# A change to a kernel

A Trainium2 kernel in raw Bass. Each change is traced through the code before it is run; then its result is given, and at the end why.

## The inputs

From the reference program:

~~~python
kernel_name = 'mk_xattn_seq_d4_seqx_r8_dd26f0'
~~~

The reference program's inputs, by name, type and shape:

~~~text
x: float32 [16, 64, 128]
ctx_1024: float32 [16, 64, 128]
itok_BxS_0_255: int32 [16, 64]
mask_BxS2_bf1: bool [16, 64]
L0_xattn_sa_in_w: float32 [384, 128]
L0_xattn_sa_in_b: float32 [384]
L0_xattn_sa_out_w: float32 [128, 128]
L0_xattn_sa_out_b: float32 [128]
L0_xattn_ca_q_w: float32 [128, 128]
L0_xattn_ca_q_b: float32 [128]
L0_xattn_ca_k_w: float32 [128, 128]
L0_xattn_ca_k_b: float32 [128]
L0_xattn_ca_v_w: float32 [128, 128]
L0_xattn_ca_v_b: float32 [128]
L0_xattn_ca_o_w: float32 [128, 128]
L0_xattn_ca_o_b: float32 [128]
L0_xattn_ffn_w1: float32 [512, 128]
L0_xattn_ffn_b1: float32 [512]
L0_xattn_ffn_w2: float32 [128, 512]
L0_xattn_ffn_b2: float32 [128]
L0_xattn_ln1_g: float32 [128]
L0_xattn_ln1_b: float32 [128]
L0_xattn_ln2_g: float32 [128]
L0_xattn_ln2_b: float32 [128]
L0_xattn_ln3_g: float32 [128]
L0_xattn_ln3_b: float32 [128]
L1_xattn_W_state: float32 [128, 128]
L1_xattn_b_state: float32 [128]
L1_xattn_W_token: float32 [128, 128]
L1_xattn_b_token: float32 [128]
L1_xattn_W_out: float32 [128, 128]
L1_xattn_b_out: float32 [128]
L1_xattn_W_upd: float32 [256, 128]
L1_xattn_b_upd: float32 [128]
L1_xattn_ln_gamma: float32 [128]
L1_xattn_ln_beta: float32 [128]
L2_xattn_Wq: float32 [128, 128]
L2_xattn_bq: float32 [128]
L2_xattn_Wk: float32 [128, 128]
L2_xattn_bk: float32 [128]
L2_xattn_Wv: float32 [128, 128]
L2_xattn_bv: float32 [128]
L2_xattn_W1: float32 [512, 128]
L2_xattn_b1: float32 [512]
L2_xattn_W2: float32 [128, 512]
L2_xattn_b2: float32 [128]
L2_xattn_ln_g: float32 [128]
L2_xattn_ln_b: float32 [128]
L3_xattn_gamma_q: float32 [128]
L3_xattn_gamma_kv: float32 [128]
L3_xattn_Wq: float32 [128, 128]
L3_xattn_Wk: float32 [128, 128]
L3_xattn_Wv: float32 [128, 128]
L3_xattn_Wo: float32 [128, 128]
~~~

## The kernel

This version passes the check below. Parts that the changes do not touch are left out, as marked.

~~~python
import concourse.bass as bass
from concourse import mybir
from contextlib import ExitStack
B, T, D, H, DH = 16, 64, 128, 16, 8
TOK = B * T
G = 4
GB = B // G
GT = GB * T
NJ = GT // 128
SP_ = H // 2
TERMS = 6
Q_PART = (0, 0, 0, 1, 1, 2)
K_PART = (0, 1, 2, 0, 1, 0)
R_TERMS = TERMS * 16
R_MASK = R_TERMS + 2
R_ALL = R_MASK + 4
STRIDE = 4
K16 = T // STRIDE
F_CHUNKS = 4
EPS = 1e-5
EPS_RMS = 1.1920929e-07
EPS_DEN = 1e-6
SCALE = DH ** -0.5
BIG = 1e30
KEY_BIG = 3e38
CST = 397
MATS = ["ident", "center", "sa_q", "sa_k", "sa_v",
        "ca_q", "ca_k", "ca_v", "l1_q", "l1_k", "l1_v", "sa_o", "ca_o", "l1_updT", "l1_updsT", "l1_outT",
        "l2_q", "l2_k", "l2_v", "l3_q", "l3_k", "l3_v", "l3_o",
        "f_w1_0", "f_w1_1", "f_w1_2", "f_w1_3", "f_w2_0", "f_w2_1", "f_w2_2", "f_w2_3",
        "g_w1_0", "g_w1_1", "g_w1_2", "g_w1_3", "g_w2_0", "g_w2_1", "g_w2_2", "g_w2_3"]
FIRST_MATS = 5
NEXT_MATS = 23
COLS = ["sa_qb", "sa_kb", "ca_qb", "ca_kb", "l1_qb", "l1_kb", "l2_qb", "l2_kb",
# ... lines 35 to 37 left out
ATT = ["sa", "ca", "l1", "l2", "l3"]
S_UNITS = {"sa": NJ * 2, "ca": 1, "l1": NJ * 2, "l2": NJ * 2, "l3": 0}
T_UNITS = {"sa": GB, "ca": 1, "l1": GB, "l2": GB, "l3": GB}
P_SLOTS = 4
STACK = {"sa": 0, "l1": 1, "l2": 0, "l3": 1}
V_BASE = {"sa": 0, "ca": 1, "l1": 0, "l2": 2, "l3": 0}
VALUES = {"sa": 0, "ca": 1, "l1": 0, "l2": 1, "l3": 0}
V_BEFORE = {"l1": "sa", "l3": "l1"}
WC_OF = {"sa": 0, "ca": 1, "l1_upd": 2, "l1_res": 3, "f": 4, "l1": 8}
ROW_OF = {"sa": 0, "ca": 1, "f": 2, "l1": 3, "l2": 4}
X_OF = {"x0": 0, "x1": 1, "x2": 0, "x3": 1, "x4": 0, "x5": 1, "x6": 0}
X_FROM = {"x1": "sa", "x2": "ca", "x3": "f", "x4": "l1", "x5": "l2"}
X_IN = {"sa": "x0", "ca": "x1", "f": "x2", "l1": "x3", "l2": "x4", "g": "x5", "l3": "x6"}
X_OUT = {"sa": "x1", "ca": "x2", "f": "x3", "l1": "x4", "l2": "x5"}
OWN = {"q": ["q_parts"], "m": ["m_row"], "av": ["divide"], "flip": ["attT"], "z": ["scale"], "flip_x": ["ln"],
       "h": ["gelu"], "y": ["x6"], "ms": ["floor"], "out": ["fin"]}
TURNS = {"s": ["max"], "k": ["k_parts"], "v": ["v_even", "v_odd"], "ctx_rows": ["ctx_normed"],
         "weights": ["weights_kept"]}
def timetable():
    jobs, tail = {}, {}
    def add(engine, cost, step, name="", g=0, i=0, after=()):
        jobs[step, name, g, i] = (engine, cost, [k if len(k) == 4 else k + (0,) * (4 - len(k)) for k in after])
        return (step, name, g, i)
# ... lines 61 to 64 left out
    def load(name):
        return ("load", name, 0, 0)
# ... lines 67 to 136 left out
    for g in groups:
        k = load("x")
        def attention(name, k):
# ... lines 140 to 164 left out
            for i in range(T_UNITS[name]):
                t = add("pe", {"ca": 1.7, "l2": .7, "l3": .7}.get(name, .45), "t", name, g, i, after=stacked)
                p = add("act", .5, "exp", name, g, i, after=[t] + ([band, cms] if name == "sa" else []))
                if name == "l3":
                    p = add("dve", .6, "square", name, g, i, after=[p])
                avs.append(add("pe", .9, "av", name, g, i, after=[p, ("v_even", name, g)]
                               + ([("v_odd", name, g)] if name != "ca" else []) + (avs[-1:] or floored)))
            k = add("dve", .6, "divide", name, g, after=avs)
            k = add("pe", .45, "flip", name, g, after=[k])
            return add("act", .3, "attT", name, g, after=[k])
        def norm(name, k):
            k = add("pe", 2.6 if name == "f" else 1.3, "z", name, g, after=[k, ("weights_kept", "", 0, 1), ("weights_kept", "", 0, 3)])
            k = add("act", .4, "var", name, g, after=[k])
            k = add("pool", .4, "rstd", name, g, after=[k])
            k = add("dve", .35, "scale", name, g, after=[k])
            k = add("pe", .45, "flip_x", name, g, after=[k])
            return add("act", .5, "ln", name, g, after=[k] + ([("k", "ca", 0)] if name == "sa" else []))
        def hidden(name, k):
            for i in range(2):
                h = add("pe", .9, "h", name, g, i, after=[k])
                k = add("act", .8, "gelu", name, g, i, after=[h] + (
                    [("k_low", "l2", gg) for gg in groups] + [("ctx_normed", "", gg) for gg in groups]
                    + [("kc_rows", ""), ("k_rows", "", 0, 1)] if name == "f" else [("k_low", "l3", g)]))
            return k
# ... lines 189 to 201 left out
    for k, (_, _, after) in jobs.items():
        for x in after:
            users.setdefault(x, []).append(k)
    def way(k):
        if k not in tail:
            tail[k] = jobs[k][1] + HOP + max([way(u) for u in users.get(k, [])], default=0)
        return tail[k]
# ... lines 209 to 211 left out
    while waiting:
# ... lines 213 to 240 left out
        engine, cost, _ = jobs[k]
# ... lines 242 to 247 left out
        ready.remove(k)
        ready |= {u for u in users.get(k, []) if u in waiting and all(x in end for x in jobs[u][2])}
        if k[0] in TURNS:
            turns.append(k)
# ... lines 252 to 254 left out
HOP, DMA_HOP, LEAD, TABLE_LOAD = .2, 2., 10., 1.3
ORDER = timetable()
SEEN = {}
NTH = {}
for k_ in ORDER:
    SEEN[k_[0]] = NTH[k_] = SEEN.get(k_[0], 0) + 1
TURN = [k_ for k_ in ORDER if k_[0] in TURNS]
T_ORDER = [k_ for k_ in ORDER if k_[0] == "t"]
L3_ORDER = [k_ for k_ in T_ORDER if k_[1] == "l3"]
def nth(step, name="", g=0, i=0):
    return NTH[step, name, g, i]
def nth_all(step, name=""):
    return max(n for k, n in NTH.items() if k[:2] == (step, name))
def nth_of_layer(step, name, g, i=0):
    return sum(k[:2] == (step, name) and n <= NTH[step, name, g, i] for k, n in NTH.items())
def readers(key):
    return [(r, NTH[(r,) + key[1:]]) for r in {**OWN, **TURNS}[key[0]] if (r,) + key[1:] in NTH]
def own_before(step, name, g, i=0):
    mine = [k for k in ORDER if k[0] in OWN and k[2] == g and not (k[0] == "av" and k[3])]
    n = mine.index((step, name, g, i))
    if not n:
        return []
    k = mine[n - 1]
    return readers(k) if k[0] != "av" else [("divide", NTH["divide", k[1], g, 0])]
def turn(step, name, g, i=0):
    n = TURN.index((step, name, g, i))
    return n % 2, (readers(TURN[n - 2]) if n >= 2 else [])
def build(nc, a, out):
    F, BF = mybir.dt.float32, mybir.dt.bfloat16
    ALU, ACT, AX = mybir.AluOpType, mybir.ActivationFunctionType, mybir.AxisListType
    ctx = ExitStack()
    with ctx:
        def sb(name, shape, dt=F):
            return ctx.enter_context(nc.sbuf_tensor(f"{name}_sb", shape, dt))
        sems = {}
        def sem(name):
            if name not in sems:
                sems[name] = ctx.enter_context(nc.semaphore(name))
            return sems[name]
        W = sb("W", [128, len(MATS), 128])
        V = sb("V", [128, len(COLS)])
        def mat(n):
            return W[:, MATS.index(n), :]
        def col(n):
            return V[:, COLS.index(n):COLS.index(n) + 1]
# ... lines 300 to 302 left out
        k_full = hid[:, 0, :].rearrange("p (g n) -> p g n", g=G)
        k_rest = hid[:, 1, :].rearrange("p (g n) -> p g n", g=G)
# ... lines 305 to 307 left out
        q_rest = sb("q_rest", [128, G, GT])
        q_part = sb("q_part", [128, 3, G, GT], BF)
        kc_part = sb("kc_part", [128, 3, B * K16], BF)
        k_part = sb("k_part", [128, 3, TOK], BF)
        attT = q_full
        att = q_rest[:, :, :].rearrange("p g (j d) -> p g j d", j=NJ)
        fin = q_full
        q_stack = sb("q_stack", [128, G, SP_, GT], BF)
        k_stack = [sb(f"k_stack{i}", [128, SP_, 2, TOK], BF) for i in range(2)]
        kc_stack = sb("kc_stack", [128, SP_, 2, K16 * B], BF)
# ... lines 318 to 320 left out
        probs = sb("probs", [128, P_SLOTS, SP_ * T])
# ... lines 322 to 326 left out
        m_col = sb("m_col", [128, G, NJ, SP_, 2])
        m_part = sb("m_part", [128, G, NJ, 2, 2, SP_], BF)
        m_row = sb("m_row", [32, G, GT], BF)
        rden = sb("rden", [128, G, NJ, H])
        var = sb("var", [128, G, NJ])
        vare = sb("vare", [128, G, NJ])
        rstd = sb("rstd", [128, G, NJ])
        half = sb("half", [128, 8])
        WC = sb("WC", [128, 9, 128])
        rows = sb("rows", [1, 5, 128])
        ones_row = sb("ones_row", [1, 128])
        ones_col = sb("ones_col", [128, 1])
# ... lines 339 to 347 left out
        cms = sb("cms", [128, B // 2])
        cmse = sb("cmse", [128, B // 2])
        crs = sb("crs", [128, B // 2])
        floor = sb("floor", [128, G, NJ])
        bank = [ctx.enter_context(nc.psum_tensor(f"bank{g}", [128, 512], F)) for g in range(G)]
        s_bank = [ctx.enter_context(nc.psum_tensor(f"s_bank{i}", [128, 512], F)) for i in range(2)]
        t_bank = [ctx.enter_context(nc.psum_tensor(f"t_bank{i}", [128, 512], F)) for i in range(2)]
        def X(x):
            return x_buf[X_OF[x]]
        def tok(g):
            return slice(g * GT, (g + 1) * GT)
        def keys(stack, rows_, s, b):
            return stack[0:rows_, s, :, :].rearrange("p e n -> p (e n)").rearrange("p (x b) -> p x b", b=B)[:, :, b]
        def stacked_k(eng, name):
            n = TERMS * 2 + (2 if name == "l1" else 0)
            eng.wait_ge(sem(f"{name}_k_stacked"), 16 * n)
        def paired(name, side, t, g, x):
            if side == "q":
                return q_part[:, t, g, :], x
            if name == "ca":
                return kc_part[:, t, :], x
            return (k_part[:, t, :].rearrange("p (k b) -> p b k", b=B)[:, g * GB:(g + 1) * GB],
                    x.rearrange("p (b k) -> p b k", b=GB))
# ... lines 371 to 401 left out
            def k_rows(i):
                sp.wait_ge(sem("const_ready"), 5)
                if i:
                    sp.wait_ge(sem("k_zero"), nth_all("k_zero"))
                else:
                    sp.wait_ge(sem("k_zero_first"), 2)
                    sp.dma_start(q_stack[R_TERMS:R_MASK, :, :, :].rearrange("r g s n -> r (g s) n"),
                                 q_ones[:].unsqueeze(1).to_broadcast([2, G * SP_, GT])
                                 ).then_inc(sem("q_ones_stacked"), 16)
                sp.dma_start(k_stack[i][R_MASK:R_ALL, :, :, :].rearrange("r s e n -> r s (e n)"),
                             k_ones.rearrange("r e n -> r (e n)").unsqueeze(1).to_broadcast([4, SP_, 2 * TOK])
                             ).then_inc(sem(f"k_rows{i}"), 16)
            def kc_rows():
                sp.wait_ge(sem("kc_zero"), nth("kc_zero"))
                sp.wait_ge(sem("const_ready"), 5)
                for e in range(2):
                    sp.dma_start(kc_stack[R_MASK:R_ALL, :, e, :],
                                 k_ones[:, e, 0:B * K16].unsqueeze(1).to_broadcast([4, SP_, B * K16])
                                 ).then_inc(sem("kc_rows"), 16)
            def km_stack():
                sp.wait_ge(sem("key_mask"), nth("key_mask"))
                sp.wait_ge(sem("k_zero"), nth_all("k_zero"))
                for e in range(2):
                    sp.dma_start(k_stack[1][R_TERMS + e:R_TERMS + e + 1, :, e, :],
                                 km[:].unsqueeze(1).to_broadcast([1, SP_, TOK])).then_inc(sem("l1_k_stacked"), 16)
            def q_to_stack(name, g):
                sp.wait_ge(sem("q_low"), nth("q_low", name, g))
                if name != "sa":
                    before = ATT[ATT.index(name) - 1]
                    sp.wait_ge(sem("t"), nth("t", before, g, T_UNITS[before] - 1))
                for t in range(TERMS):
                    sp.dma_start(q_stack[16 * t:16 * t + 16, g, :, :], q_part[:, Q_PART[t], g, :]
                                 ).then_inc(sem(f"q_stacked{g}"), 16)
# ... lines 435 to 454 left out
        def _(pe):
            def take(step, name, g, i=0):
                for reader, n in own_before(step, name, g, i):
                    pe.wait_ge(sem(reader), n)
                return bank[g]
            def take_turn(step, name, g, i=0):
                which, before = turn(step, name, g, i)
                for reader, n in before:
                    pe.wait_ge(sem(reader), n)
                return s_bank[which]
            def mm(o, l, r, start=True, stop=True):
                return pe.matmul(o, l, r, start=start, stop=stop)
            def x_ready(name, g):
                x = X_IN[name]
                if x == "x0":
                    pe.wait_ge(sem("x_loaded"), 16)
                elif x == "x6":
                    pe.wait_ge(sem("x6"), nth("x6", "g", g))
                else:
                    pe.wait_ge(sem("ln"), nth("ln", X_FROM[x], g))
# ... lines 475 to 535 left out
            def values_ca(g):
                o = take_turn("v", "ca", g)
                pe.wait_ge(sem("w2_loaded"), 16)
                pe.wait_ge(sem("ctx_rep"), 1)
                for i in range(GB):
                    b = g * GB + i
                    for pi in range(2):
                        rows_ = ctx_rep[:, b, pi, :, :, :].rearrange("p a e k -> p (a e k)")
                        w = mat("ca_v").rearrange("p (a c n) -> p a c n", a=4, c=2)[:, :, pi, :]
                        c = (i * 2 + pi) * 64
                        last = mm(o[:, c:c + 64].rearrange("p (a n) -> p a n", a=4), rows_, w)
                last.then_inc(sem("v"), 1)
# ... lines 548 to 579 left out
            def max_rows(name, g):
                o = take("m", name, g)[0:32, 0:GT // 2].bitcast(BF)
                pe.wait_ge(sem("max_parts"), nth("max_parts", name, g))
                pe.wait_ge(sem("const_ready"), 5)
                for j in range(NJ):
                    last = pe.transpose(o[:, j * 128:(j + 1) * 128],
                                        m_part[:, g, j, :, :, :].rearrange("p a e s -> p (a e s)"), identb[:, :])
                last.then_inc(sem("m"), 1)
            def scores_t(name, g, i):
                u = T_ORDER.index(("t", name, g, i))
                if i == 0:
                    if name == "l3":
                        pe.wait_ge(sem(f"q_stacked{g}"), 16 * TERMS * (ATT.index(name) + 1))
                        stacked_k(pe, name)
                        pe.wait_ge(sem("band"), 1)
                    else:
                        pe.wait_ge(sem(f"m_stacked{g}"), 16 * (ATT.index(name) + 1))
                        pe.wait_ge(sem("q_ones_stacked"), 16)
                        if name == "ca":
                            pe.wait_ge(sem("kc_rows"), 32)
                        else:
                            pe.wait_ge(sem(f"k_rows{STACK[name]}"), 16)
                if u >= 2:
                    pe.wait_ge(sem("exp"), nth(*("exp",) + T_ORDER[u - 2][1:]))
                o = t_bank[u % 2]
                if name == "ca":
                    for ii in range(GB):
                        b = g * GB + ii
                        for s in range(SP_):
                            c, k = 32 * (s // 2), ii * 128 + (s % 2) * 64
                            last = mm(o[c:c + 32, k:k + 64], keys(kc_stack, R_ALL, s, b),
                                      q_stack[0:R_ALL, g, s, ii * T:(ii + 1) * T])
                    last.then_inc(sem("t"), 1)
                    return
                b = g * GB + i
                r = R_TERMS if name == "l3" else R_ALL
                masked = name in ("l2", "l3")
                if masked:
                    m = causal[:, 1, :] if name == "l2" else band[:, b * T:(b + 1) * T]
                    mm(o[:, :].rearrange("p (s q) -> p s q", s=SP_), two_i[:, :],
                       m.unsqueeze(1).to_broadcast([64, SP_, 64]))
                for s in range(SP_):
                    last = pe.matmul(o[:, s * T:(s + 1) * T], keys(k_stack[STACK[name]], r, s, b),
                                     q_stack[0:r, g, s, i * T:(i + 1) * T],
                                     start=not masked, stop=True, skip_group_check=masked)
                last.then_inc(sem("t"), 1)
            def attend(name, g, i):
                u = T_ORDER.index(("t", name, g, i))
                if i == 0:
                    take("av", name, g)
                    pe.wait_ge(sem("v_even"), nth("v_even", name, g))
                    if name != "ca":
                        pe.wait_ge(sem("v_odd"), nth("v_odd", name, g))
                    pe.wait_ge(sem("v_base"), nth("v_base", i=V_BASE[name]))
                if name == "l3":
                    pe.wait_ge(sem("square"), nth("square", name, g, i))
                else:
                    pe.wait_ge(sem("exp"), nth("exp", name, g, i))
                ve = v_ext[VALUES[name]]
                for ii in range(GB) if name == "ca" else (i,):
                    b = g * GB + ii
                    c = 64 * (ii % 2)
                    o = bank[g][c:c + 64, (ii // 2) * 144:(ii // 2) * 144 + 144]
                    if name == "ca":
                        for pi in range(2):
                            last = mm(o.rearrange("p (a c n) -> p a c n", a=4, c=2)[:, :, pi, :],
                                      probs[:, u % P_SLOTS, ii * 128 + pi * 64:ii * 128 + pi * 64 + 64],
                                      ve[:, b, :, :, :].rearrange("p s e n -> p (s e n)")[:, pi * 72:pi * 72 + 72]
                                      .rearrange("p (a n) -> p a n", a=4))
                    else:
                        for s in range(SP_):
                            last = mm(o[:, s * 18:s * 18 + 18], probs[:, u % P_SLOTS, s * T:(s + 1) * T],
                                      ve[:, b, s, :, :].rearrange("p e n -> p (e n)"))
                last.then_inc(sem("av"), 1)
            def flip(step, name, g, signal):
                o = take(step, name, g)
                pe.wait_ge(sem(signal), nth(signal, name, g))
                for j in range(NJ):
                    last = pe.transpose(o[:, j * 128:(j + 1) * 128], att[:, g, j, :], mat("ident"))
                last.then_inc(sem(step), 1)
            def centred(name, g):
# ... lines 661 to 667 left out
                for j in range(NJ):
# ... lines 669 to 673 left out
                        for c in range(F_CHUNKS):
                            last = mm(o, hid[:, c, t], WC[:, WC_OF["f"] + c, :], start=False, stop=c == F_CHUNKS - 1)
                    else:
                        w = mat("center") if name == "l2" else WC[:, WC_OF[name], :]
                        last = mm(o, attT[:, g, j * 128:(j + 1) * 128], w, start=False)
                last.then_inc(sem("z"), 1)
            def hidden(name, g, i):
                x_ready(name, g)
                o = take("h", name, g, i)
                for c in range(2):
                    last = mm(o[:, c * GT:(c + 1) * GT], mat(f"{name}_w1_{2 * i + c}"), X(X_IN[name])[:, tok(g)])
                last.then_inc(sem("h"), 1)
            for step, name, g, i in ORDER:
# ... lines 687 to 700 left out
                elif step == "q":
# ... lines 702 to 705 left out
                    o = take("q", name, g)
                    mm(o[:, 0:GT], mat(f"{name}_q"), X(X_IN[name])[:, tok(g)]).then_inc(sem("q"), 1)
                elif step == "s":
                    scores(name, g, i)
# ... lines 710 to 712 left out
                    scores_t(name, g, i)
                elif step == "av":
                    attend(name, g, i)
                elif step == "flip":
                    flip("flip", name, g, "divide")
                elif step == "z":
                    centred(name, g)
# ... lines 720 to 730 left out
                elif step == "ms":
                    o = take("ms", name, g)
                    pe.wait_ge(sem("x_sq"), nth("x_sq", name, g))
                    for j in range(NJ):
                        last = mm(o[:, j:j + 1], k_full[:, g, j * 128:(j + 1) * 128], ones_col[:, :])
                    last.then_inc(sem("ms"), 1)
                elif step == "out":
                    o = take("out", "", g)
# ... lines 739 to 745 left out
        def _(act):
# ... lines 747 to 773 left out
            def value_half(name, g):
                act.wait_ge(sem("v"), nth("v", name, g))
                act.wait_ge(sem("v_base"), nth("v_base", i=V_BASE[name]))
                if name in V_BEFORE:
                    act.wait_ge(sem("av"), nth_all("av", V_BEFORE[name]))
                src = s_bank[turn("v", name, g)[0]][64:128, 0:256].rearrange("p (c d) -> p c d", d=DH)
                dst = v_ext[VALUES[name]][64:128, g * GB:(g + 1) * GB, :, :, :].rearrange("p b s e n -> p (b s) e n")
                act.activation(dst[:, :, 1, 0:DH], src, ACT.Copy).then_inc(sem("v_odd"), 1)
# ... lines 782 to 791 left out
                    act.wait_ge(sem("av"), nth(*("av",) + T_ORDER[u - P_SLOTS][1:]))
# ... lines 793 to 798 left out
            for step, name, g, i in ORDER:
# ... lines 800 to 833 left out
                    act.wait_ge(sem("flip"), nth("flip", name, g))
# ... lines 835 to 841 left out
                elif step == "ln":
# ... lines 843 to 845 left out
                    act.activation(X(X_OUT[name])[:, tok(g)], bank[g][:, 0:GT], ACT.Identity,
                                   bias=col(f"{name}_lb"), scale=col(f"{name}_lg")).then_inc(sem("ln"), 1)
                elif step == "gelu":
                    act.wait_ge(sem("h"), nth("h", name, g, i))
                    if name == "f" and i == 0:
                        act.wait_ge(sem("k_low"), nth_all("k_low", "l2"))
                        act.wait_ge(sem("ctx_rows"), nth_all("ctx_rows"))
                        act.wait_ge(sem("kc_rows"), 32)
# ... lines 854 to 860 left out
                    last.then_inc(sem("gelu"), 1)
                elif step == "x_sq":
                    act.wait_ge(sem("x6"), nth("x6", "g", g))
                    act.activation(k_full[:, g, :], X("x6")[:, tok(g)], ACT.Square, scale=D ** -0.5
                                   ).then_inc(sem("x_sq"), 1)
                elif step == "fin":
                    act.wait_ge(sem("out"), nth("out", "", g))
                    act.activation(fin[:, g, :], bank[g][:, 0:GT], ACT.Copy).then_inc(sem("fin"), 1)
        @block.vector
        def _(dve):
            def weights_kept(i):
                dve.wait_ge(sem("weights"), nth("weights", i=i))
                o = s_bank[turn("weights", "", 0, i)[0]]
                if i < 2:
                    last = dve.tensor_copy(WC[:, 4 * i:4 * i + 4, :].rearrange("p a n -> p (a n)"), o[:, :])
                elif i == 2:
                    dve.tensor_copy(WC[:, 8, :], o[:, 0:128])
                    last = dve.tensor_copy(rows[:, 4, :], o[0:1, 128:256])
                else:
                    last = dve.tensor_copy(rows[:, 0:4, :].rearrange("p a n -> p (a n)"), o[0:1, :])
                last.then_inc(sem("weights_kept"), 1)
# ... lines 882 to 890 left out
                                      ).then_inc(sem("v_even"), 1)
                    return
                if name in V_BEFORE:
                    dve.wait_ge(sem("av"), nth_all("av", V_BEFORE[name]))
                src = o[0:64, 0:256].rearrange("p (c d) -> p c d", d=DH)
                dst = v_ext[VALUES[name]][0:64, g * GB:(g + 1) * GB, :, :, :].rearrange("p b s e n -> p (b s) e n")
                dve.tensor_copy(dst[:, :, 0, 0:DH], src).then_inc(sem("v_even"), 1)
            def key_mask():
                dve.wait_ge(sem("km_loaded"), 16)
                dve.tensor_scalar(km[:].rearrange("p (k b) -> p b k", b=B),
                                  km_u8[:].rearrange("p (b k) -> p b k", b=B), -1.0, KEY_BIG, ALU.add, ALU.mult
                                  ).then_inc(sem("key_mask"), 1)
            def band_mask():
                dve.wait_ge(sem("idx_loaded"), 16)
                dve.tensor_scalar(dist, idx, cst[0:64, 386:387], None, ALU.subtract).then_inc(sem("distance"), 1)
                dve.wait_ge(sem("distance"), 1)
                dve.tensor_tensor(dist, dist, dist, ALU.mult).then_inc(sem("distance"), 1)
                dve.wait_ge(sem("distance"), 2)
                dve.tensor_scalar(band[:], dist, 1.0, -BIG, ALU.is_gt, ALU.mult).then_inc(sem("band"), 1)
            def maxima(name, g, i):
                dve.wait_ge(sem("s"), nth("s", name, g, i))
                if name == "ca":
                    o, w = m_col[:, g, :, :, :].rearrange("p j s e -> p (j s e)"), K16
                else:
                    o, w = m_col[:, g, i // 2, 4 * (i % 2):4 * (i % 2) + 4, :].rearrange("p s e -> p (s e)"), T
                dve.tensor_reduce(o, s_bank[turn("s", name, g, i)[0]][:, :].rearrange("p (c k) -> p c k", k=w),
                                  AX.X, ALU.max).then_inc(sem("max"), 1)
            def max_parts(name, g):
                dve.wait_ge(sem("max"), max(nth("max", name, g, i) for i in range(S_UNITS[name])))
                src = m_col[:, g, :, :, :].rearrange("p j s e -> p j e s")
                dve.tensor_scalar(m_part[:, g, :, 0, :, :], src, -1.0, None, ALU.mult).then_inc(sem("max_hi"), 1)
                dve.wait_ge(sem("max_hi"), nth("max_parts", name, g))
                dve.tensor_tensor(m_part[:, g, :, 1, :, :], src, m_part[:, g, :, 0, :, :], ALU.add
                                  ).then_inc(sem("max_parts"), 1)
            def divide(name, g):
                src = bank[g][:, 0:NJ * 144].rearrange("p (h n) -> p h n", n=DH + 1)
                rd = rden[:, g, :, :].rearrange("p j h -> p (j h)")
                dve.wait_ge(sem("av"), nth("av", name, g, T_UNITS[name] - 1))
                den = src[:, :, DH]
                if name == "l3":
                    dve.wait_ge(sem("floor"), nth("floor", name, g))
                    dve.tensor_tensor(rden[:, g, :, :], den.rearrange("p (j h) -> p j h", j=NJ),
                                      floor[:, g, :].unsqueeze(2).to_broadcast([128, NJ, H]),
                                      ALU.max).then_inc(sem("den_floored"), 1)
                    dve.wait_ge(sem("den_floored"), nth_of_layer("divide", name, g))
                    den = rd
                dve.reciprocal(rd, den).then_inc(sem("rden"), 1)
                dve.wait_ge(sem("rden"), nth("divide", name, g))
                dve.tensor_tensor(att[:, g, :, :].rearrange("p j (h n) -> p (j h) n", n=DH), src[:, :, 0:DH],
                                  rd.unsqueeze(2).to_broadcast([128, NJ * H, DH]), ALU.mult
                                  ).then_inc(sem("divide"), 1)
            dve.memset(k_stack[0][:, 0:4, :, :].bitcast(F), 0.0).then_inc(sem("k_zero_first"), 1)
            dve.memset(ones_row[:], 1.0)
            dve.memset(ones_col[:], 1.0)
            dve.memset(q_ones[:], 1.0).then_inc(sem("const_ready"), 1)
            for step, name, g, i in ORDER:
# ... lines 947 to 971 left out
                                      ).then_inc(sem("k_rest"), 1)
                elif step == "k_mid":
                    dve.wait_ge(sem("k_rest"), nth("k_rest", name, g))
# ... lines 975 to 996 left out
                elif step == "q_rest":
                    dve.wait_ge(sem("q_parts"), nth("q_parts", name, g))
                    dve.tensor_tensor(q_rest[:, g, :], q_full[:, g, :], q_part[:, 0, g, :], ALU.subtract
                                      ).then_inc(sem("q_rest"), 1)
                elif step == "q_mid":
                    dve.wait_ge(sem("q_rest"), nth("q_rest", name, g))
                    dve.tensor_copy(q_part[:, 1, g, :], q_rest[:, g, :]).then_inc(sem("q_mid"), 1)
                elif step == "q_low":
                    dve.wait_ge(sem("q_mid"), nth("q_mid", name, g))
# ... lines 1006 to 1008 left out
                    maxima(name, g, i)
                elif step == "max_parts":
                    max_parts(name, g)
                elif step == "divide":
                    divide(name, g)
                elif step == "scale":
                    dve.wait_ge(sem("rstd"), nth("rstd", name, g))
                    dve.tensor_tensor(att[:, g, :, :], bank[g][:, 0:GT].rearrange("p (j d) -> p j d", j=NJ),
                                      rstd[:, g, :].unsqueeze(2).to_broadcast([128, NJ, 128]), ALU.mult
                                      ).then_inc(sem("scale"), 1)
                elif step == "x6":
                    dve.wait_ge(sem("y"), nth("y", "g", g))
                    dve.scalar_tensor_tensor(X("x6")[:, tok(g)], bank[g][:, 0:GT], col("g_b2"), X("x5")[:, tok(g)],
                                             ALU.add, ALU.add).then_inc(sem("x6"), 1)
                elif step == "floor":
                    dve.wait_ge(sem("ms"), nth("ms", name, g))
                    dve.tensor_scalar(floor[:, g, :], bank[g][:, 0:NJ], EPS_DEN / SCALE ** 2,
                                      EPS_RMS * EPS_DEN / SCALE ** 2, ALU.mult, ALU.add).then_inc(sem("floor"), 1)
                elif step == "square":
                    u = T_ORDER.index(("t", name, g, i))
                    n = L3_ORDER.index(("t", name, g, i))
                    dve.wait_ge(sem("exp"), nth("exp", name, g, i))
                    dve.wait_ge(sem("av"), nth(*("av",) + T_ORDER[u - P_SLOTS][1:]))
                    dve.tensor_tensor(probs[:, u % P_SLOTS, :], relu[:, n % 2, :], relu[:, n % 2, :], ALU.mult
                                      ).then_inc(sem("square"), 1)
        @block.gpsimd
        def _(pool):
            def v_base(i):
# ... lines 1037 to 1039 left out
                if i == 1:
                    flat = v_ext[1][:, :, :, :, :].rearrange("p b s e n -> p (b s e) n")
                    pool.tensor_copy(flat[:, :, DH].rearrange("p (c a) -> p c a", a=8),
                                     e_mask.unsqueeze(1).to_broadcast([128, 2 * B, 8])).then_inc(sem("v_base"), 1)
                    return
                if i == 2:
                    pool.wait_ge(sem("av"), nth_all("av", "ca"))
# ... lines 1047 to 1093 left out
def kernel(**inp):
    import numpy as np
    import concourse.bacc as bacc
    from concourse.bass_utils import run_bass_kernel_spmd
    def arr(n):
        return np.asarray(inp[n])
    def by_feature(w):
        return w.reshape(w.shape[:-1] + (SP_, 2, DH)).swapaxes(-3, -2).swapaxes(-2, -1).reshape(w.shape)
    L0, L1, L2, L3 = "L0_xattn_", "L1_xattn_", "L2_xattn_", "L3_xattn_"
    sa_w, sa_b = arr(L0 + "sa_in_w"), arr(L0 + "sa_in_b")
    upd, tokw = arr(L1 + "W_upd"), arr(L1 + "W_token")
    f1, f2 = arr(L0 + "ffn_w1").T, arr(L0 + "ffn_w2")
    g1, g2 = arr(L2 + "W1").T, arr(L2 + "W2").T
    m = {
# ... lines 1108 to 1110 left out
        "ca_q": by_feature(arr(L0 + "ca_q_w").T), "ca_k": by_feature(arr(L0 + "ca_k_w").T),
        "ca_v": arr(L0 + "ca_v_w").T,
        "l1_q": by_feature(arr(L1 + "W_state")), "l1_k": by_feature(tokw), "l1_v": tokw,
        "sa_o": arr(L0 + "sa_out_w"), "ca_o": arr(L0 + "ca_o_w"),
        "l1_updT": upd[D:].T, "l1_updsT": upd[:D].T, "l1_outT": arr(L1 + "W_out").T,
        "l2_q": by_feature(arr(L2 + "Wq").T), "l2_k": by_feature(arr(L2 + "Wk").T), "l2_v": arr(L2 + "Wv").T,
        "l3_q": by_feature(arr(L3 + "Wq").T), "l3_k": by_feature(arr(L3 + "Wk").T), "l3_v": arr(L3 + "Wv").T,
        "l3_o": arr(L3 + "Wo").T,
    }
    for c in range(F_CHUNKS):
        s = slice(c * D, (c + 1) * D)
        m[f"f_w1_{c}"], m[f"f_w2_{c}"] = f1[:, s], f2[:, s]
        m[f"g_w1_{c}"], m[f"g_w2_{c}"] = g1[:, s], g2[s, :]
    v = {
        "sa_qb": by_feature(sa_b[0:D]), "sa_kb": by_feature(sa_b[D:2 * D]), "sa_vb": sa_b[2 * D:],
        "ca_qb": by_feature(arr(L0 + "ca_q_b")), "ca_kb": by_feature(arr(L0 + "ca_k_b")),
        "l1_qb": by_feature(arr(L1 + "b_state")), "l1_kb": by_feature(arr(L1 + "b_token")),
        "l2_qb": by_feature(arr(L2 + "bq")), "l2_kb": by_feature(arr(L2 + "bk")),
        "sa_ob": arr(L0 + "sa_out_b"), "ca_vb": arr(L0 + "ca_v_b"), "ca_ob": arr(L0 + "ca_o_b"),
        "f_b2": arr(L0 + "ffn_b2"), "l1_tb": arr(L1 + "b_token"), "l1_ob": arr(L1 + "b_out"),
        "l1_ub": arr(L1 + "b_upd"), "l2_vb": arr(L2 + "bv"), "g_b2": arr(L2 + "b2"),
        "sa_lg": arr(L0 + "ln1_g"), "sa_lb": arr(L0 + "ln1_b"), "ca_lg": arr(L0 + "ln2_g"), "ca_lb": arr(L0 + "ln2_b"),
        "f_lg": arr(L0 + "ln3_g"), "f_lb": arr(L0 + "ln3_b"), "l1_lg": arr(L1 + "ln_gamma"),
# ... lines 1134 to 1151 left out
    a = {n: nc.dram_tensor(f"in_{n}", x.shape, mybir.dt.from_np(x.dtype), kind="ExternalInput").ap()
         for n, x in arrays.items()}
    out = nc.dram_tensor("out", (TOK, D), mybir.dt.float32, kind="ExternalOutput").ap()
# ... lines 1155 to 1158 left out
~~~

## The check

Each version is built for the chip and then run in the instruction-level simulator with its race detector on. The run must end, and the outputs must be finite and agree with the reference within bounds. A version can fail by a data race, a semaphore race, a deadlock, NaN or inf, wrong values, a read of memory that it has not written, or a refusal by the build. The simulator fills memory that was never written with NaN and refuses most reads of bytes that still belong to an earlier tile.

## Change 1, to the kernel above

~~~diff
--- before.py
+++ after.py
@@ -26,7 +26,7 @@
 CST = 397
 MATS = ["ident", "center", "sa_q", "sa_k", "sa_v",
         "ca_q", "ca_k", "ca_v", "l1_q", "l1_k", "l1_v", "sa_o", "ca_o", "l1_updT", "l1_updsT", "l1_outT",
-        "l2_q", "l2_k", "l2_v", "l3_q", "l3_k", "l3_v", "l3_o",
+        "l2_q", "l2_k", "l2_v", "l3_q", "l3_k", "l3_v", "l3_o", "center_att",
         "f_w1_0", "f_w1_1", "f_w1_2", "f_w1_3", "f_w2_0", "f_w2_1", "f_w2_2", "f_w2_3",
         "g_w1_0", "g_w1_1", "g_w1_2", "g_w1_3", "g_w2_0", "g_w2_1", "g_w2_2", "g_w2_3"]
 FIRST_MATS = 5
@@ -167,10 +167,12 @@
                 p = add("act", .5, "exp", name, g, i, after=[t] + ([band, cms] if name == "sa" else []))
                 if name == "l3":
                     p = add("dve", .6, "square", name, g, i, after=[p])
-                avs.append(add("pe", .9, "av", name, g, i, after=[p, ("v_even", name, g)]
-                               + ([("v_odd", name, g)] if name != "ca" else []) + (avs[-1:] or floored)))
-            k = add("dve", .6, "divide", name, g, after=avs)
-            k = add("pe", .45, "flip", name, g, after=[k])
+                avs.append(add("pe", .9 if name == "ca" else .5, "av", name, g, i, after=[p, ("v_even", name, g)]
+                               + ([("v_odd", name, g)] if name != "ca" else []) + (avs[-1:] or floored)
+                               + ([("divide", name, g, 0)] if i == 2 else [])))
+                if i != 2 and i != 0 or name == "ca":
+                    k = add("dve", .6, "divide", name, g, i // 2, after=avs[-2:])
+            k = add("pe", .45 if name == "ca" else .8, "flip", name, g, after=[k])
             return add("act", .3, "attT", name, g, after=[k])
         def norm(name, k):
             k = add("pe", 2.6 if name == "f" else 1.3, "z", name, g, after=[k, ("weights_kept", "", 0, 1), ("weights_kept", "", 0, 3)])
@@ -263,6 +265,8 @@
 L3_ORDER = [k_ for k_ in T_ORDER if k_[1] == "l3"]
 def nth(step, name="", g=0, i=0):
     return NTH[step, name, g, i]
+def nth_last(step, name, g):
+    return max(n for k, n in NTH.items() if k[:3] == (step, name, g))
 def nth_all(step, name=""):
     return max(n for k, n in NTH.items() if k[:2] == (step, name))
 def nth_of_layer(step, name, g, i=0):
@@ -275,7 +279,7 @@
     if not n:
         return []
     k = mine[n - 1]
-    return readers(k) if k[0] != "av" else [("divide", NTH["divide", k[1], g, 0])]
+    return readers(k) if k[0] != "av" else [("divide", nth_last("divide", k[1], g))]
 def turn(step, name, g, i=0):
     n = TURN.index((step, name, g, i))
     return n % 2, (readers(TURN[n - 2]) if n >= 2 else [])
@@ -311,6 +315,7 @@
         k_part = sb("k_part", [128, 3, TOK], BF)
         attT = q_full
         att = q_rest[:, :, :].rearrange("p g (j d) -> p g j d", j=NJ)
+        att_b = q_rest[:, :, :].rearrange("p g (b d) -> p g b d", b=GB)
         fin = q_full
         q_stack = sb("q_stack", [128, G, SP_, GT], BF)
         k_stack = [sb(f"k_stack{i}", [128, SP_, 2, TOK], BF) for i in range(2)]
@@ -327,7 +332,7 @@
         m_col = sb("m_col", [128, G, NJ, SP_, 2])
         m_part = sb("m_part", [128, G, NJ, 2, 2, SP_], BF)
         m_row = sb("m_row", [32, G, GT], BF)
-        rden = sb("rden", [128, G, NJ, H])
+        rden = sb("rden", [128, G, GB, SP_])
         var = sb("var", [128, G, NJ])
         vare = sb("vare", [128, G, NJ])
         rstd = sb("rstd", [128, G, NJ])
@@ -348,7 +353,7 @@
         cms = sb("cms", [128, B // 2])
         cmse = sb("cmse", [128, B // 2])
         crs = sb("crs", [128, B // 2])
-        floor = sb("floor", [128, G, NJ])
+        floor = sb("floor", [128, G, GB])
         bank = [ctx.enter_context(nc.psum_tensor(f"bank{g}", [128, 512], F)) for g in range(G)]
         s_bank = [ctx.enter_context(nc.psum_tensor(f"s_bank{i}", [128, 512], F)) for i in range(2)]
         t_bank = [ctx.enter_context(nc.psum_tensor(f"t_bank{i}", [128, 512], F)) for i in range(2)]
@@ -636,21 +641,32 @@
                 else:
                     pe.wait_ge(sem("exp"), nth("exp", name, g, i))
                 ve = v_ext[VALUES[name]]
-                for ii in range(GB) if name == "ca" else (i,):
-                    b = g * GB + ii
-                    c = 64 * (ii % 2)
-                    o = bank[g][c:c + 64, (ii // 2) * 144:(ii // 2) * 144 + 144]
-                    if name == "ca":
+                if name == "ca":
+                    for ii in range(GB):
+                        c = 64 * (ii % 2)
+                        o = bank[g][c:c + 64, (ii // 2) * 144:(ii // 2) * 144 + 144]
                         for pi in range(2):
                             last = mm(o.rearrange("p (a c n) -> p a c n", a=4, c=2)[:, :, pi, :],
                                       probs[:, u % P_SLOTS, ii * 128 + pi * 64:ii * 128 + pi * 64 + 64],
-                                      ve[:, b, :, :, :].rearrange("p s e n -> p (s e n)")[:, pi * 72:pi * 72 + 72]
-                                      .rearrange("p (a n) -> p a n", a=4))
-                    else:
-                        for s in range(SP_):
-                            last = mm(o[:, s * 18:s * 18 + 18], probs[:, u % P_SLOTS, s * T:(s + 1) * T],
-                                      ve[:, b, s, :, :].rearrange("p e n -> p (e n)"))
+                                      ve[:, g * GB + ii, :, :, :].rearrange("p s e n -> p (s e n)")
+                                      [:, pi * 72:pi * 72 + 72].rearrange("p (a n) -> p a n", a=4))
+                else:
+                    if i == 2:
+                        pe.wait_ge(sem("divide"), nth("divide", name, g, 0))
+                    b = g * GB + i
+                    for a in range(4):
+                        o = i % 2 * 144 + a * 36
+                        last = mm(bank[g][:, o:o + 36], probs[:, u % P_SLOTS, a * 128:(a + 1) * 128],
+                                  ve[:, b, 2 * a:2 * a + 2, :, :].rearrange("p s e n -> p (s e n)"))
                 last.then_inc(sem("av"), 1)
+            def flip_att(name, g):
+                o = take("flip", name, g)
+                pe.wait_ge(sem("divide"), nth_last("divide", name, g))
+                for i in range(GB):
+                    for c in range(2):
+                        h = slice(64 * c, 64 * c + 64)
+                        last = mm(o[h, i * T:(i + 1) * T], att_b[h, g, i, :], mat("ident")[h, h])
+                last.then_inc(sem("flip"), 1)
             def flip(step, name, g, signal):
                 o = take(step, name, g)
                 pe.wait_ge(sem(signal), nth(signal, name, g))
@@ -674,7 +690,7 @@
                         for c in range(F_CHUNKS):
                             last = mm(o, hid[:, c, t], WC[:, WC_OF["f"] + c, :], start=False, stop=c == F_CHUNKS - 1)
                     else:
-                        w = mat("center") if name == "l2" else WC[:, WC_OF[name], :]
+                        w = mat("center_att") if name == "l2" else WC[:, WC_OF[name], :]
                         last = mm(o, attT[:, g, j * 128:(j + 1) * 128], w, start=False)
                 last.then_inc(sem("z"), 1)
             def hidden(name, g, i):
@@ -713,6 +729,8 @@
                     scores_t(name, g, i)
                 elif step == "av":
                     attend(name, g, i)
+                elif step == "flip" and name != "ca":
+                    flip_att(name, g)
                 elif step == "flip":
                     flip("flip", name, g, "divide")
                 elif step == "z":
@@ -731,8 +749,9 @@
                 elif step == "ms":
                     o = take("ms", name, g)
                     pe.wait_ge(sem("x_sq"), nth("x_sq", name, g))
-                    for j in range(NJ):
-                        last = mm(o[:, j:j + 1], k_full[:, g, j * 128:(j + 1) * 128], ones_col[:, :])
+                    for n in range(GB):
+                        sq = (k_full if n < 2 else k_rest)[:, g, n % 2 * 128:n % 2 * 128 + 128]
+                        last = mm(o[:, n:n + 1], sq, ones_col[:, :])
                     last.then_inc(sem("ms"), 1)
                 elif step == "out":
                     o = take("out", "", g)
@@ -861,8 +880,12 @@
                     last.then_inc(sem("gelu"), 1)
                 elif step == "x_sq":
                     act.wait_ge(sem("x6"), nth("x6", "g", g))
-                    act.activation(k_full[:, g, :], X("x6")[:, tok(g)], ACT.Square, scale=D ** -0.5
-                                   ).then_inc(sem("x_sq"), 1)
+                    for n, sq in enumerate((k_full, k_rest)):
+                        x = X("x6")[:, g * GT + n * 128:g * GT + n * 128 + 128].rearrange("p (b q) -> p b q", b=2)
+                        last = act.activation(sq[:, g, :].rearrange("p (b c q) -> p b c q", b=2, c=2),
+                                              x.unsqueeze(2).to_broadcast([128, 2, 2, T]), ACT.Square,
+                                              scale=D ** -0.5)
+                    last.then_inc(sem("x_sq"), 1)
                 elif step == "fin":
                     act.wait_ge(sem("out"), nth("out", "", g))
                     act.activation(fin[:, g, :], bank[g][:, 0:GT], ACT.Copy).then_inc(sem("fin"), 1)
@@ -922,23 +945,40 @@
                 dve.wait_ge(sem("max_hi"), nth("max_parts", name, g))
                 dve.tensor_tensor(m_part[:, g, :, 1, :, :], src, m_part[:, g, :, 0, :, :], ALU.add
                                   ).then_inc(sem("max_parts"), 1)
-            def divide(name, g):
+            def divide_ca(g):
                 src = bank[g][:, 0:NJ * 144].rearrange("p (h n) -> p h n", n=DH + 1)
-                rd = rden[:, g, :, :].rearrange("p j h -> p (j h)")
-                dve.wait_ge(sem("av"), nth("av", name, g, T_UNITS[name] - 1))
-                den = src[:, :, DH]
-                if name == "l3":
-                    dve.wait_ge(sem("floor"), nth("floor", name, g))
-                    dve.tensor_tensor(rden[:, g, :, :], den.rearrange("p (j h) -> p j h", j=NJ),
-                                      floor[:, g, :].unsqueeze(2).to_broadcast([128, NJ, H]),
-                                      ALU.max).then_inc(sem("den_floored"), 1)
-                    dve.wait_ge(sem("den_floored"), nth_of_layer("divide", name, g))
-                    den = rd
-                dve.reciprocal(rd, den).then_inc(sem("rden"), 1)
-                dve.wait_ge(sem("rden"), nth("divide", name, g))
+                rd = rden[:, g, :, :].rearrange("p b h -> p (b h)")
+                dve.wait_ge(sem("av"), nth("av", "ca", g))
+                dve.reciprocal(rd, src[:, :, DH]).then_inc(sem("rden"), 1)
+                dve.wait_ge(sem("rden"), nth("divide", "ca", g))
                 dve.tensor_tensor(att[:, g, :, :].rearrange("p j (h n) -> p (j h) n", n=DH), src[:, :, 0:DH],
                                   rd.unsqueeze(2).to_broadcast([128, NJ * H, DH]), ALU.mult
                                   ).then_inc(sem("divide"), 1)
+            def divide(name, g, i):
+                src = bank[g][:, 0:288].rearrange("p (x c m) -> p x c m", x=8, c=2)
+                rd = rden[:, g, 2 * i:2 * i + 2, :].rearrange("p b h -> p (b h)")
+                dve.wait_ge(sem("av"), max(nth("av", name, g, 2 * i), nth("av", name, g, 2 * i + 1)))
+                den = src[:, :, 0, DH::DH + 1]
+                if name == "l3":
+                    dve.wait_ge(sem("floor"), nth("floor", name, g))
+                    dve.tensor_tensor(rd.rearrange("p (b a e) -> p b a e", b=2, e=2),
+                                      den.rearrange("p (b a) e -> p b a e", b=2),
+                                      floor[:, g, 2 * i:2 * i + 2].unsqueeze(2).unsqueeze(3).to_broadcast([128, 2, 4, 2]),
+                                      ALU.max).then_inc(sem("den_floored"), 1)
+                    dve.wait_ge(sem("den_floored"), nth_of_layer("divide", name, g, i))
+                    dve.reciprocal(rd, rd).then_inc(sem("rden"), 1)
+                else:
+                    dve.reciprocal(rd.rearrange("p (x e) -> p x e", e=2), den).then_inc(sem("rden"), 1)
+                dve.wait_ge(sem("rden"), nth("divide", name, g, i))
+                for c in range(2):
+                    h = slice(64 * c, 64 * c + 64)
+                    for e in range(2):
+                        last = dve.tensor_tensor(
+                            att_b[h, g, 2 * i:2 * i + 2, :].rearrange("p b (a e n) -> p (b a) e n", a=4, e=2)[:, :, e, :],
+                            src[h, :, c, e * (DH + 1):e * (DH + 1) + DH],
+                            rd[h, :].rearrange("p (x e) -> p x e", e=2)[:, :, e].unsqueeze(2).to_broadcast([64, 8, DH]),
+                            ALU.mult)
+                last.then_inc(sem("divide"), 1)
             dve.memset(k_stack[0][:, 0:4, :, :].bitcast(F), 0.0).then_inc(sem("k_zero_first"), 1)
             dve.memset(ones_row[:], 1.0)
             dve.memset(ones_col[:], 1.0)
@@ -1009,8 +1049,10 @@
                     maxima(name, g, i)
                 elif step == "max_parts":
                     max_parts(name, g)
+                elif step == "divide" and name == "ca":
+                    divide_ca(g)
                 elif step == "divide":
-                    divide(name, g)
+                    divide(name, g, i)
                 elif step == "scale":
                     dve.wait_ge(sem("rstd"), nth("rstd", name, g))
                     dve.tensor_tensor(att[:, g, :, :], bank[g][:, 0:GT].rearrange("p (j d) -> p j d", j=NJ),
@@ -1022,7 +1064,7 @@
                                              ALU.add, ALU.add).then_inc(sem("x6"), 1)
                 elif step == "floor":
                     dve.wait_ge(sem("ms"), nth("ms", name, g))
-                    dve.tensor_scalar(floor[:, g, :], bank[g][:, 0:NJ], EPS_DEN / SCALE ** 2,
+                    dve.tensor_scalar(floor[:, g, :], bank[g][:, 0:GB], EPS_DEN / SCALE ** 2,
                                       EPS_RMS * EPS_DEN / SCALE ** 2, ALU.mult, ALU.add).then_inc(sem("floor"), 1)
                 elif step == "square":
                     u = T_ORDER.index(("t", name, g, i))
@@ -1099,6 +1141,8 @@
         return np.asarray(inp[n])
     def by_feature(w):
         return w.reshape(w.shape[:-1] + (SP_, 2, DH)).swapaxes(-3, -2).swapaxes(-2, -1).reshape(w.shape)
+    def att_order(w):
+        return w.reshape(w.shape[:-1] + (4, 2, 2 * DH)).swapaxes(-3, -2).reshape(w.shape)
     L0, L1, L2, L3 = "L0_xattn_", "L1_xattn_", "L2_xattn_", "L3_xattn_"
     sa_w, sa_b = arr(L0 + "sa_in_w"), arr(L0 + "sa_in_b")
     upd, tokw = arr(L1 + "W_upd"), arr(L1 + "W_token")
@@ -1111,23 +1155,24 @@
         "ca_q": by_feature(arr(L0 + "ca_q_w").T), "ca_k": by_feature(arr(L0 + "ca_k_w").T),
         "ca_v": arr(L0 + "ca_v_w").T,
         "l1_q": by_feature(arr(L1 + "W_state")), "l1_k": by_feature(tokw), "l1_v": tokw,
-        "sa_o": arr(L0 + "sa_out_w"), "ca_o": arr(L0 + "ca_o_w"),
-        "l1_updT": upd[D:].T, "l1_updsT": upd[:D].T, "l1_outT": arr(L1 + "W_out").T,
+        "sa_o": att_order(arr(L0 + "sa_out_w")), "ca_o": arr(L0 + "ca_o_w"),
+        "l1_updT": upd[D:].T, "l1_updsT": upd[:D].T, "l1_outT": att_order(arr(L1 + "W_out").T),
         "l2_q": by_feature(arr(L2 + "Wq").T), "l2_k": by_feature(arr(L2 + "Wk").T), "l2_v": arr(L2 + "Wv").T,
         "l3_q": by_feature(arr(L3 + "Wq").T), "l3_k": by_feature(arr(L3 + "Wk").T), "l3_v": arr(L3 + "Wv").T,
-        "l3_o": arr(L3 + "Wo").T,
+        "l3_o": att_order(arr(L3 + "Wo")).T,
+        "center_att": att_order(np.eye(D, dtype=np.float32) - np.float32(1 / D)).T,
     }
     for c in range(F_CHUNKS):
         s = slice(c * D, (c + 1) * D)
         m[f"f_w1_{c}"], m[f"f_w2_{c}"] = f1[:, s], f2[:, s]
         m[f"g_w1_{c}"], m[f"g_w2_{c}"] = g1[:, s], g2[s, :]
     v = {
-        "sa_qb": by_feature(sa_b[0:D]), "sa_kb": by_feature(sa_b[D:2 * D]), "sa_vb": sa_b[2 * D:],
+        "sa_qb": by_feature(sa_b[0:D]), "sa_kb": by_feature(sa_b[D:2 * D]), "sa_vb": att_order(sa_b[2 * D:]),
         "ca_qb": by_feature(arr(L0 + "ca_q_b")), "ca_kb": by_feature(arr(L0 + "ca_k_b")),
         "l1_qb": by_feature(arr(L1 + "b_state")), "l1_kb": by_feature(arr(L1 + "b_token")),
         "l2_qb": by_feature(arr(L2 + "bq")), "l2_kb": by_feature(arr(L2 + "bk")),
         "sa_ob": arr(L0 + "sa_out_b"), "ca_vb": arr(L0 + "ca_v_b"), "ca_ob": arr(L0 + "ca_o_b"),
-        "f_b2": arr(L0 + "ffn_b2"), "l1_tb": arr(L1 + "b_token"), "l1_ob": arr(L1 + "b_out"),
+        "f_b2": arr(L0 + "ffn_b2"), "l1_tb": att_order(arr(L1 + "b_token")), "l1_ob": arr(L1 + "b_out"),
         "l1_ub": arr(L1 + "b_upd"), "l2_vb": arr(L2 + "bv"), "g_b2": arr(L2 + "b2"),
         "sa_lg": arr(L0 + "ln1_g"), "sa_lb": arr(L0 + "ln1_b"), "ca_lg": arr(L0 + "ln2_g"), "ca_lb": arr(L0 + "ln2_b"),
         "f_lg": arr(L0 + "ln3_g"), "f_lb": arr(L0 + "ln3_b"), "l1_lg": arr(L1 + "ln_gamma"),
~~~

### Trace

1. Hunks in order.
- MATS gains "center_att" after "l3_o".
- The timetable gives divide an index `i // 2`, makes av 2 depend on divide 0, and alters costs.
- `nth_last` is new, and `own_before` uses it for av.
- `att_b` is a second view of `q_rest`. `rden` becomes [128,G,GB,SP_] and `floor` becomes [128,G,GB].
- `attend` writes four 128-row products per batch, and `flip_att` is new.
- l2's z takes `center_att`. ms makes four columns, and x_sq writes `k_full` and `k_rest`.
- `divide_ca` is split off, `divide` takes i, and floor reads GB columns.
- Host: `att_order` is applied to sa_o, l1_outT, l3_o, center_att, sa_vb and l1_tb.

2. MATS index. The first three rows hold 5 + 11 + 7 = 23 names, so "center_att" is index 23. That is the first one past `NEXT_MATS = 23`, in the same part as f_w1 and f_w2. The load lines are left out. In the timetable z depends on `weights_kept` 1 and 3, and the f entries of WC derive from f_w2, while layer f's hidden reads f_w1 on PE long before l2's z. A PE wait that covers those later matrices therefore covers this one, if the part is loaded as one piece. `m` defines the name.

3. Sizes. W grows by 512 bytes. `rden` held 4·2·16 = 128 floats and now holds 4·4·8 = 128. `floor` goes from 8 to 16 floats, or 32 bytes. The total cannot be formed from the printed lines, and the growth is small.

4. The av product. Is the layout right? For a = 0, `probs[:, .., 0:128]` holds s = 0 in columns 0 to 63 and s = 1 in 64 to 127. The right side is `ve[:, b, 0:2]`, 2·2·9 = 36 columns. Output partition 64c+q, column block s', holds probs of s = 2a+c against values of s = 2a+s'. The useful blocks have s' = c. For a = 3, i odd, the offset is 144 + 108 = 252, ending at 288, inside the 512-float bank. The lhsT is 128 by 128, which is legal.

5. Denominators. `src[:, :, 0, DH::DH+1]` picks columns 8 and 17 of block s' = 0 for both partition halves. The lower half is right directly. For partitions 64 to 127 it is the sum of the s = 2a+1 probs against the mask column of s = 2a. This agrees only if the mask column depends on e and not on s within the pair. `v_base` is partly left out, but a softmax denominator over even or odd keys needs the same e mask for each s in these layers, so the passing result implies it. The ca mask has a different period, and ca keeps its own divide.

6. Numerators. For c = 1, e = 1: `src[64:128, :, 1, 9:17]`, shape [64,8,8]. The destination is `att_b[64:128, g, 2i:2i+2, :]` split as (b a) e n, where a has stride 16 and b has 64 = 4·16, so the merge holds. The shape is [64,8,8]. `rd` is [64,8] broadcast. The four instructions cover both halves and both e, so every byte of `att_b[:, g, 2i:2i+2]` is written. Each has one PSUM tensor and one SBUF tensor, starting at 0 or 64, so neither the one-PSUM-input limit nor the two-quadrant hang applies.

7. Bank reuse within a layer. av 0 and av 1 fill columns 0 to 287, and divide 0 waits for `max(nth(av,0), nth(av,1))`. av 2 overwrites columns 0 to 143 while divide 0 may be reading: `if i == 2: pe.wait_ge(sem("divide"), nth("divide", name, g, 0))` closes it. av 3 follows on PE behind that wait. divide 1 waits for av 2 and av 3. All 288 columns on 128 partitions are written before each read. Each product starts afresh, so bits cleared by a neighbour's start cost nothing.

8. Last reader. flip, the next owner of the bank, takes `nth_last("divide", ...)`, the count of divide 1. `mine` drops av with nonzero i, so av 0 stands for the layer and the next owner waits for the last divide. For ca there is one divide, and the value is as before.

9. Counts. `rden` rises once per divide, ca included, and is waited at `nth("divide", name, g, i)`. `den_floored` rises once per l3 divide and is waited at `nth_of_layer(..., i)`, which counts l3 divides up to this one. Both agree. The changed multi-instruction steps increment their own semaphore on the last only. The Trainium skill's PSUM page states that the VectorE and ScalarE queues are strict FIFO.

10. Deadlock? ORDER comes from a dependency graph, and av 2's edge on divide 0 is in it: av 0, av 1, divide 0, av 2, av 3, divide 1. Earlier i have longer tails, so they stay first. exp and square wait for the av four units back. The slot rules of the scheduler are left out, so it cannot be shown line by line that each such av stands earlier in ORDER. The new divide needs no slot itself, so it adds no cycle with slots.

11. `flip_att`. lhsT `att_b[h, g, i, :]` is [64,64] and rhs is ident [64,64] from the same partitions. The output goes to `o[h, 64i:64i+64]`. The partition becomes 64c + (a e n), and the column is the token i·64+q, as attT had. Do two row tiles in one bank collide? c = 0 writes quadrants 0 and 1, and c = 1 writes 2 and 3. The Trainium skill's PSUM page measures that collision on one bank and quadrant, which these never share.

12. Feature order. The original feature is (a c e n), and attT holds (c a e n). `att_order` reshapes to (4,2,16) and swaps, giving (c, a, en). sa_o and l1_outT are [out,in], so the last axis is right. l3_o permutes the inputs and then transposes. `center_att` has permuted input rows. sa_vb and l1_tb multiply the permuted side; `weights` is left out, but this matches. l2_vb stays plain and would pair with the plain `center`. ca stays in head order throughout.

13. x_sq and floor. n = 0 writes batches 0 and 1, each repeated for c, into 2·2·64 = 256 columns of `k_full`. n = 1 does batches 2 and 3 in `k_rest`. ms column 3 reads `k_rest` columns 128 to 255, both copies of batch 3, so row 64c+q gets the token's mean square. `floor[:, g, 2i:2i+2]` broadcast to [128,2,4,2] fits `den`.

14. Is `k_rest` free then? It is hid chunk 1 of group g, last read by y's products and by l3's key split. x_sq waits for x6, x6 for y, y for gelu, and the timetable's gelu follows `k_low` of l3. The same chain guards `k_full`, and groups do not overlap.

15. att bytes. `att_b` aliases `q_rest`. divide 0 follows this layer's scores, hence the query split on the same DVE. The earlier layer's flip_x read precedes ln, which q needed.

16. Weighing. No fault was found. The riskiest new access is av 2 overwriting columns that divide 0 reads, closed by the wait on divide 0. What stays open is the left-out mask columns, the weight products and the scheduler's slot rules. The forecast is a pass.

Verdict before the run: it passes the check (chance of passing: 84 in 100).

### Result

The version passed the check.

## Why change 1 passed

A near version failed with a data race:

~~~text
PsumBankConflict: PSUM bank conflict (core 0): DVE READ(bank0) and the earlier PE WRITE(bank0) both use PSUM bank 0, partitions 0-31, and nothing orders them: the earlier instruction is PE instruction #231 and engine DVE is only synchronized with PE instructions through #219.
Prior Instruction I-731 :  PE Matmult out=[dt.float32@bank0_set+396:[[512, 128], [1, 36]]] in=[dt.float32@v_ext0_sb_set+540:[[2304, 128], [1, 36]], dt.float32@probs_sb_set+1408:[[2048, 128], [1, 128]]] start_tensor_calc=True stop_tensor_calc=True tile_size=(128, 128) tile_position=(0, 0)  update:S[av]++1
[cut]
~~~

From that version to this one (the hunks that bear on the fault; 2 others are left out):

~~~diff
--- before.py
+++ after.py
@@ -39,6 +39,4 @@
 S_UNITS = {"sa": NJ * 2, "ca": 1, "l1": NJ * 2, "l2": NJ * 2, "l3": 0}
 T_UNITS = {"sa": GB, "ca": 1, "l1": GB, "l2": GB, "l3": GB}
-UNIT_BATCH = (0, 1, 3, 2)
-UNIT_SLOT = (0, 1, 2, 1)
 P_SLOTS = 4
 STACK = {"sa": 0, "l1": 1, "l2": 0, "l3": 1}
@@ -172,5 +170,5 @@
                 avs.append(add("pe", .9 if name == "ca" else .5, "av", name, g, i, after=[p, ("v_even", name, g)]
                                + ([("v_odd", name, g)] if name != "ca" else []) + (avs[-1:] or floored)
-                               + ([("divide", name, g, 0)] if i == 3 else [])))
+                               + ([("divide", name, g, 0)] if i == 2 else [])))
                 if i != 2 and i != 0 or name == "ca":
                     k = add("dve", .6, "divide", name, g, i // 2, after=avs[-2:])
@@ -654,9 +652,9 @@
                                       [:, pi * 72:pi * 72 + 72].rearrange("p (a n) -> p a n", a=4))
                 else:
-                    if i == 3:
+                    if i == 2:
                         pe.wait_ge(sem("divide"), nth("divide", name, g, 0))
-                    b = g * GB + UNIT_BATCH[i]
+                    b = g * GB + i
                     for a in range(4):
-                        o = UNIT_SLOT[i] * 144 + a * 36
+                        o = i % 2 * 144 + a * 36
                         last = mm(bank[g][:, o:o + 36], probs[:, u % P_SLOTS, a * 128:(a + 1) * 128],
                                   ve[:, b, 2 * a:2 * a + 2, :, :].rearrange("p s e n -> p (s e n)"))
@@ -958,5 +956,5 @@
                                   ).then_inc(sem("divide"), 1)
             def divide(name, g, i):
-                src = bank[g][:, 144 * i:144 * i + 288].rearrange("p (x c m) -> p x c m", x=8, c=2)
+                src = bank[g][:, 0:288].rearrange("p (x c m) -> p x c m", x=8, c=2)
                 rd = rden[:, g, 2 * i:2 * i + 2, :].rearrange("p b h -> p (b h)")
                 dve.wait_ge(sem("av"), max(nth("av", name, g, 2 * i), nth("av", name, g, 2 * i + 1)))
~~~

In one layer, products 0 and 1 fill columns 0 to 287 of the group's bank and divide 0 reads them. Product 2 then writes the same bank. What keeps this right is `if i == 2: pe.wait_ge(sem("divide"), nth("divide", name, g, 0))`. Product 3 follows on the PE queue, and divide 1 waits for both.

The near version gave product 2 its own columns, `UNIT_SLOT = (0, 1, 2, 1)`, and put the wait only under `if i == 3:`. The message's output offset 396 is 2·144 + 3·36, the last product of unit 2. Its value offset 540 is 3·144 + 108, which is batch 3, as `UNIT_BATCH[2]` gives. The columns are disjoint from divide 0's 0 to 287, yet the bank is the same. DVE was synchronized only through #219 and the write is #231. The reader is likely an instruction of divide 0; the message as printed does not name it.

The deciding rule stands both in the message and in the Trainium skill's PSUM page: two engines on one bank and quadrant must be ordered, whatever the columns. By that page an overlap on the chip raises `PSUM_COLLISION` and corrupts reads; this was not run there.

The trace in hindsight. The forecast was right. Step 7 decided it: it names the wait at `i == 2` and the wait of divide 1 on both its products. It argues by overwritten columns 0 to 143; the near run shows that disjoint columns would need the wait too. One reason in step 5 is misworded: `e` is the even or odd head of a pair, as `by_feature` and `dst[:, :, 1, 0:DH]` on partitions 64 to 127 show, not even or odd keys. Its conclusion that the mask column must depend on `e` alone stands. Step 2 (the load of "center_att"), step 5 (the mask columns), step 10 (the scheduler's slots), step 12 (the weight products) and step 14 (the gelu wait) rested partly on left-out lines. The pass settles these in the simulator: values agreed, the run ended and no race was reported. It settles nothing about the chip.

To carry over. When a PSUM accumulator is divided in halves so that a VectorE read can alternate with matmuls, check that the first matmul after each read waits for it whenever it touches the same bank and quadrant, even if its columns are new.
